# A change to a kernel

A Trainium2 kernel in raw Bass. Each change is traced through the code before it is run; then its result is given, and at the end why.

## The inputs

From the reference program:

~~~python
kernel_name = 'mk_decoder_preln_d1_seqx_r2_0d7545'
~~~

The reference program's inputs, by name, type and shape:

~~~text
x: float32 [16, 256, 512]
ctx_1024: float32 [16, 256, 512]
fside_BxSxS2_0: float32 [16, 256, 256]
L0_attn_Wr: float32 [1024, 512]
L0_attn_br: float32 [1024]
L0_attn_Wk: float32 [1024, 512]
L0_attn_bk: float32 [1024]
L0_attn_Wv: float32 [1024, 512]
L0_attn_bv: float32 [1024]
L0_attn_Wo: float32 [512, 1024]
L0_attn_bo: float32 [512]
L0_attn_time_decay: float32 [1024]
L0_attn_U: float32 [1024]
L0_xattn_Wq: float32 [512, 512]
L0_xattn_bq: float32 [512]
L0_xattn_Wk: float32 [512, 512]
L0_xattn_bk: float32 [512]
L0_xattn_Wv: float32 [512, 512]
L0_xattn_bv: float32 [512]
L0_xattn_Wo: float32 [512, 512]
L0_xattn_bo: float32 [512]
L0_ffn_W_r: float32 [512, 512]
L0_ffn_W_k: float32 [512, 512]
L0_ffn_W_v: float32 [512, 512]
L0_ffn_mu_r: float32 [512]
L0_ffn_mu_k: float32 [512]
~~~

## The kernel

This version passes the check below. Parts that the changes do not touch are left out, as marked.

~~~python
import math
from contextlib import ExitStack
import concourse.bass as bass
from concourse import mybir
F32 = mybir.dt.float32
F32R = mybir.dt.float32r
ALU = mybir.AluOpType
ACT = mybir.ActivationFunctionType
AX = mybir.AxisListType
P = 128
B, T, C = 16, 256, 512
BT = 2
# ... lines 13 to 15 left out
KC = C // P
H = 1024
HC = H // P
# ... lines 19 to 26 left out
def wait(eng, sem, value):
    if not isinstance(value, int) or value > 0:
        eng.wait_ge(sem, value)
def over_tiles(eng, body, tail=1):
# ... lines 31 to 35 left out
def is_first(i):
    return isinstance(i, int) and i == 0
def is_last(i):
    return isinstance(i, int) and i == NT - 1
def tile_of(dram, i):
    if isinstance(i, int):
        return dram[i * BT:(i + 1) * BT].rearrange("b (h p) c -> p (b h) c", p=P)
    return dram[bass.ds(i * BT, BT)].rearrange("b (h p) c -> p (b h) c", p=P)
def three(pe, out, pairs, before=None):
# ... lines 45 to 52 left out
def fold(pe, sh, a, b, banks, chunks, before=None):
    for e in chunks:
# ... lines 55 to 57 left out
        for j in (1, 0, 3, 2):
            if e == 0 and before:
                before(j)
            cols = slice(j * P, (j + 1) * P)
# ... lines 62 to 66 left out
class Shared:
    def __init__(self, nc, ctx):
        def sb(name, shape):
            return ctx.enter_context(nc.sbuf_tensor(name, shape, F32))
# ... lines 71 to 85 left out
        self.id_sb = sb("ident_sb", [P, P])
        self.xin, self.xres = sb("xin", [P, SUB, C]), sb("xres", [P, SUB, C])
        self.bcol = sb("bcol", [P, 3, KC])
        self.out_row = sb("out_row", [P, C])
        self.mu_sb = sb("mu_sb", [P, 2, KC])
        self.stats, self.mv = sb("stats", [P, SUB, 6]), sb("mv", [P, SUB, 2])
        self.rstd, self.half, self.eps = sb("rstd", [P, SUB]), sb("half", [P, SUB]), sb("eps", [P, SUB])
# ... lines 93 to 95 left out
        self.fold_hi = {m: self.slot(f"b_{m}_hi", F32R, j) for m, j in (("wq", 12), ("wk", 13), ("wv", 10), ("wo", 11))}
        self.fold_lo = {m: self.slot(f"b_{m}_lo", F32R, 2 * j) for j, m in enumerate(("wq", "wk", "wv", "wo"))}
        self.fold_high, self.wq_rest, self.wk_rest, self.fold_done, self.bias_left = (
            ctx.enter_context(nc.semaphore(n)) for n in ("fold_high", "wq_rest", "wk_rest", "fold_done", "bias_left"))
        self.qb = sb("qb", [P, KC])
        self.k_or_row = sb("k_or_row", [P, BT * (T + 2)])
        self.rk_row = self.k_or_row[:, 0:C]
        self.bqk = sb("bqk", [P, 1])
        self.bwide = self.slot("bwide", F32, 8)
# ... lines 105 to 108 left out
        self.x2_in = ctx.enter_context(nc.semaphore("x2_in"))
    def slot(self, name, dt, j, n=1):
        return self.nc.alloc_sbuf_tensor_at(name, [P, n * KC, C], dt,
                                             offset=self.slot_base + j * KC * C * 4)
def attention_pass(nc, sh, x, w_kvr, wo_t, cols, bo_b, trem, scanmask, ident, x1, cross):
    with ExitStack() as ctx:
        def sb(name, shape, dt=F32):
            return ctx.enter_context(nc.sbuf_tensor("a_" + name, shape, dt))
        def sem(name):
            return ctx.enter_context(nc.semaphore("a_" + name))
# ... lines 119 to 125 stand in the diff
        xt_lo = (sh.slot("a_xt_lo", F32R, 13), sb("xu_lo", [P, KC, N], F32R))
        bo_sb, trem_sb, mask_sb = sb("bo", [P, C]), sb("trem", [P, T]), sb("mask", [P, BT * (T + 1)])
        col = sb("col", [P, 5, HC])
        nbr, buk, negw = (sb(n, [P, HC]) for n in ("nbr", "buk", "negw"))
        shift, nmr = sb("shift", [P, 1]), sb("nmr", [P, SUB])
        eu, euv, yy = (sb(n, [P, BT, T]) for n in ("eu", "euv", "yy"))
        ee, ss, sv = (sb(n, [P, BT * (T + 1)]) for n in ("ee", "ss", "sv"))
        y_hi, y_lo = sb("y_hi", [P, 2, N], F32R), sb("y_lo", [P, 2, N], F32R)
# ... lines 134 to 136 left out
        flat = lambda a: a[:, :, :].rearrange("p b t -> p (b t)")
        ps = {m: sh.bank[j][:, :].rearrange("p (b t) -> p b t", b=BT) for j, m in enumerate(WM)}
        work, acc = sh.bank[3], sh.bank[4:]
        work3 = work[:, :].rearrange("p (b t) -> p b t", b=BT)
        def turn_bank(i, k):
# ... lines 142 to 148 stand in the diff
        mixed = {m: sem("mixed_" + m) for m in WM}
        edge_k, edge_v = sem("edge_k"), sem("edge_v")
        eu_exp, e_exp, r_exp, ln_done, rc_done, yhi_done, xhi_done, whi_done, normed = (
            sem(n) for n in ("eu_exp", "e_exp", "r_exp", "ln_done", "rc_done", "yhi_done", "xhi_done", "whi_done",
                             "normed"))
        arg_done, eu_clip, e_clip, ev_done, euv_done, s_scan, sv_scan, t_done, d_done, q_done, rd_done, y_done = (
            sem(n) for n in ("arg_done", "eu_clip", "e_clip", "ev_done", "euv_done", "s_scan", "sv_scan", "t_done",
                             "d_done", "q_done", "rd_done", "y_done"))
        xlo_done, st_done, mv_done, res_done, setup = (
            sem(n) for n in ("xlo_done", "st_done", "mv_done", "res_done", "setup"))
        bwide_done, dots_done = sem("bwide_done"), sem("dots_done")
        b_done, a_done, ylo_done, veps_done, nmean_done, rstd_made, rstd_done, bo_added, consts_set = (
# ... lines 161 to 174 stand in the diff
                body(i, 1)
                body(i + 1, 0)
            body(NT - 1, 1)
        block = ctx.enter_context(nc.Block())
        @block.sync
# ... lines 180 to 198 stand in the diff
                sp.wait_ge(res_done, i * SUB)
                sp.dma_start(tile_of(x1, i - 1), xres[:, :, :]).then_inc(stored, 16)
                sp.wait_ge(stored, i * 16)
                sp.dma_start(xres[:, :, :], tile_of(x, i)).then_inc(res_in, 16)
            for i in (NT - 1, NT):
                sp.wait_ge(res_done, i * SUB)
                sp.dma_start(tile_of(x1, i - 1), xres[:, :, :]).then_inc(stored, 16)
                if i < NT:
                    sp.wait_ge(stored, i * 16)
                    sp.dma_start(xres[:, :, :], tile_of(x, i)).then_inc(res_in, 16)
                    for m in WM:
                        sp.wait_ge(proj[m], i * HC + KC)
                    for m in ("wq", "wk", "wv", "wo"):
                        sp.dma_start(sh.fold_raw[m][:, :, :], cross[m]).then_inc(sh.fold_in, 16)
                    sp.wait_ge(turned, NT * KC)
                    sp.dma_start(xin[:, :, :], tile_of(x1, 0)).then_inc(sh.x1_in, 16)
# ... lines 215 to 217 left out
        def _(pe):
            te = nc.tensor
            def turn(i, k):
                wait(pe, normed, i * SUB + SUB)
                if not is_first(i):
                    wait(pe, xlo_done, i * KC + k)
                    wait(pe, y_done, (i - 1) * HC + 3 + k)
                for s in range(SUB):
                    last = te.transpose(turn_bank(i, k)[:, s * P:(s + 1) * P], xin[:, s, k * P:(k + 1) * P],
                                        id_sb[:, :])
                last.then_inc(turned, 1)
# ... lines 229 to 231 left out
            def project(m, i, par, c):
                g = i * HC + c
                def split(k):
                    wait(pe, xlo_done, i * KC + k + 1)
                if is_first(i):
                    pe.wait_ge(wlo_done[m], c + 1)
                wait(pe, {"k": arg_done, "v": ev_done, "r": d_done}[m], g)
                three(te, flat(ps[m]), [operands(m, par, c, k) for k in range(KC)],
                      split if c == 0 and m == "k" else None).then_inc(proj[m], 1)
            def output(i, c):
                g = i * HC + c
                if is_first(i):
                    pe.wait_ge(wlo_done["o"], c + 1)
# ... lines 245 to 262 left out
            raw = sh.fold_raw
            pe.wait_ge(consts_in, 16 * NCONST)
            for k in range(KC):
                turn(0, k)
            def body(i, par):
                for c in range(HC):
# ... lines 269 to 272 left out
                    if is_last(i) and c == HC - 1:
# ... lines 274 to 276 left out
                        bias_product(sh.bank[0][:, :], lambda e: wide(2, e),
                                     lambda e: raw["wk"][:, e, :]).then_inc(sh.bias_folded, 1)
                    if c >= LAG:
                        output(i, c - LAG)
                    elif not is_first(i):
                        output(i - 1, HC + c - LAG)
            in_pairs(pe, body)
            pe.wait_ge(ev_done, LAST)
            bias_product(sh.bank[1][:, :], lambda e: wide(0, e),
                         lambda e: raw["wq"][:, e, :]).then_inc(sh.bias_folded, 1)
            output(NT - 1, HC - 2)
            pe.wait_ge(dots_done, 1 + KC)
            one = mask_sb[:, 1:2]
            te.matmul(sh.bank[0][:, 0:1], wide(3, 0), one, start=True, stop=True).then_inc(sh.bias_folded, 1)
            pe.wait_ge(d_done, LAST)
            bias_product(sh.bank[2][:, :], lambda e: wide(1, e),
                         lambda e: raw["wo"][:, e, :]).then_inc(sh.bias_folded, 1)
# ... lines 294 to 298 left out
            fold(te, sh, "wq", "wk", sh.bank, (0,), bank_left)
            output(NT - 1, HC - 1)
            fold(te, sh, "wq", "wk", sh.bank, range(1, KC)).then_inc(sh.fold_done, 1)
        @block.scalar
        def _(act):
# ... lines 304 to 311 stand in the diff
                sc.activation(xin[:, s, :], xin[:, s, :], ACT.Identity, bias=nmr[:, s:s + 1],
                              scale=rstd[:, s:s + 1]).then_inc(normed, 1)
            def xt_high(i, par, k):
                wait(act, turned, i * KC + k + 1)
                if not is_first(i):
                    wait(act, proj["r"], (i - 1) * HC)
                sc.activation(xt_hi[par][:, k, :], turn_bank(i, k)[:, :], ACT.Copy).then_inc(xhi_done, 1)
            def leave(m, g):
# ... lines 320 to 328 left out
                sc.activation(u3[:, :, 1:], ps[m][:, :, :], ACT.Copy, scale=MIX[m]).then_inc(left[m], 1)
            def edge(m, g, done):
                act.wait_ge(mixed[m], g + 1)
                sc.activation(ps[m][:, :, T - 1:T], u3[:, :, T - 1:T], ACT.Copy).then_inc(done, 1)
            def exp_u(g, c):
# ... lines 334 to 336 left out
                sc.activation(eu[:, :, :], ps["k"][:, :, :], ACT.Exp, bias=buk[:, c:c + 1]).then_inc(eu_exp, 1)
            def exp_e(g, c):
                act.wait_ge(arg_done, g + 1)
                sc.activation(ee3[:, :, 1:], ee3[:, :, 1:], ACT.Exp, bias=col[:, 1, c:c + 1]).then_inc(e_exp, 1)
            def exp_r(g, c):
                act.wait_ge(mixed["r"], g + 1)
                sc.activation(ps["r"][:, :, 0:T - 1], ps["r"][:, :, 0:T - 1], ACT.Exp, bias=nbr[:, c:c + 1],
                              scale=-1.0).then_inc(r_exp, 1)
                sc.activation(ps["r"][:, :, T - 1:T], u3[:, :, T - 1:T], ACT.Exp, bias=nbr[:, c:c + 1],
                              scale=-1.0).then_inc(r_exp, 1)
            def log_d(g, evicted):
# ... lines 348 to 350 left out
                sc.activation(work3[:, :, :], ss3[:, :, 0:T], ACT.Ln, scale=2.0 ** -LN_SHIFT).then_inc(ln_done, 1)
            def first_reciprocal(g):
                act.wait_ge(ln_done, g + 1)
                sc.activation(work3[:, :, :], work3[:, :, :], ACT.Exp, scale=-1.0,
                              bias=shift[:, 0:1]).then_inc(rc_done, 1)
            def y_high(g, c):
                act.wait_ge(y_done, g + 1)
                wait(act, wo_done, g - 1)
                sc.activation(y_hi[:, c % 2, :], flat(yy), ACT.Copy).then_inc(yhi_done, 1)
            for s in range(SUB):
                normalise(0, s)
            for n in range(4):
# ... lines 363 to 368 stand in the diff
                for c in range(HC):
# ... lines 370 to 378 stand in the diff
                    edge("k", g, edge_k)
                    exp_u(g, c)
                    leave("v", g)
                    exp_e(g, c)
                    if back:
# ... lines 384 to 389 stand in the diff
                    exp_r(g, c)
                    k = c - 3
                    if 0 <= k < KC and ahead:
                        xt_high(i + 1, 1 - par, k)
                        log_d(g, (i + 1) * KC + k + 1)
                    else:
                        log_d(g, 0)
            def fold_split_high(e, a, b):
                for m in (a, b):
                    sc.activation(sh.fold_hi[m][:, e, :], sh.fold_raw[m][:, e, :], ACT.Copy).then_inc(sh.fold_high, 1)
# ... lines 400 to 404 left out
            y_high(LAST - 1, HC - 1)
            act.wait_ge(proj["r"], LAST)
            for e in range(KC):
                fold_split_high(e, "wv", "wo")
        @block.vector
        def _(dve):
# ... lines 411 to 417 stand in the diff
                ve.tensor_tensor(xt_lo[par][:, k, :], turn_bank(i, k)[:, :], xt_hi[par][:, k, :].bitcast(F32),
                                 ALU.subtract).then_inc(xlo_done, 1)
            def mix(m, g):
                dve.wait_ge(left[m], g + 1)
                ve.scalar_tensor_tensor(out=ps[m][:, :, 0:T - 1], in0=ps[m][:, :, 1:T], scalar=1.0 - MIX[m],
                                        in1=u3[:, :, 0:T - 1], op0=ALU.mult, op1=ALU.add).then_inc(mixed[m], 1)
            def decayed(g, c):
                dve.wait_ge(eu_exp, g + 1)
                ve.scalar_tensor_tensor(out=ee3[:, :, 1:],
                                        in0=trem_sb[:, :].unsqueeze(1).to_broadcast([P, BT, T]),
# ... lines 428 to 433 left out
            def scan_e(g):
                dve.wait_ge(e_clip, g + 1)
                ve.tensor_tensor_scan(ss[:, :], mask_sb[:, :], ee[:, :], 0.0, ALU.mult, ALU.add).then_inc(s_scan, 1)
            def weigh(g, c):
                dve.wait_ge(edge_v, g + 1)
                wait(dve, a_done, g)
                ve.scalar_tensor_tensor(out=euv[:, :, :], in0=ps["v"][:, :, :], scalar=col[:, 2, c:c + 1],
                                        in1=eu[:, :, :], op0=ALU.add, op1=ALU.mult).then_inc(euv_done, 1)
                dve.wait_ge(s_scan, g + 1)
                ve.scalar_tensor_tensor(out=ee3[:, :, 1:], in0=ps["v"][:, :, :], scalar=col[:, 2, c:c + 1],
                                        in1=ee3[:, :, 1:], op0=ALU.add, op1=ALU.mult).then_inc(ev_done, 1)
            def scan_ev(g):
                dve.wait_ge(ev_done, g + 1)
                ve.tensor_tensor_scan(sv[:, :], mask_sb[:, :], ee[:, :], 0.0, ALU.mult, ALU.add).then_inc(sv_scan, 1)
# ... lines 448 to 466 left out
            def statistics(i, s):
                if is_first(i):
                    dve.wait_ge(x0_in[s], 16)
                elif s == 0:
                    dve.wait_ge(x_in, i * 16)
                ve.bn_stats(stats[:, s, :], xin[:, s, :]).then_inc(st_done, 1)
# ... lines 473 to 475 left out
            def residual(i, subs):
                if 0 in subs:
                    wait(dve, wo_done, i * HC + HC)
                    wait(dve, bo_added, i + 1)
                for s in subs:
                    ve.tensor_tensor(xres[:, s, :], xres[:, s, :], acc[s][:, :], ALU.subtract).then_inc(res_done, 1)
# ... lines 482 to 484 left out
                statistics(0, s)
            dve.wait_ge(st_done, SUB)
            aggregate(0)
            dve.wait_ge(consts_in, 16 * NCONST)
# ... lines 489 to 496 stand in the diff
                dve.wait_ge(proj["v"], (NT - 1) * HC + KC)
                for j, b in enumerate((1, 2, 0)):
                    ve.tensor_copy(sh.bwide[:, j, :].rearrange("p (k r) -> p k r", k=KC),
                                   sh.bcol[:, b, :].unsqueeze(2).to_broadcast([P, KC, P])
                                   ).then_inc(bwide_done, 1)
                ve.tensor_tensor_reduce(out=sh.bwide[:, 3, C - KC:], in0=sh.bcol[:, 0, :],
# ... lines 503 to 505 left out
                ve.tensor_copy(sh.bwide[:, 3, 0:P], sh.bqk[:, 0:1].to_broadcast([P, P])
                               ).then_inc(bwide_done, 1)
            def body(i, par):
                for c in range(HC):
# ... lines 510 to 518 stand in the diff
                    decayed(g, c)
                    if back:
# ... lines 521 to 528 stand in the diff
                    weigh(g, c)
                    mix("r", g)
                    scan_ev(g)
                    one_plus(g)
# ... lines 533 to 538 stand in the diff
                    if c == 1:
                        if ahead:
                            dve.wait_ge(st_done, (i + 1) * SUB + SUB)
                        if not is_first(i):
                            residual(i - 1, (0, 1))
                        if ahead:
                            aggregate(i + 1)
                    if is_last(i) and c == HC - 2:
# ... lines 547 to 553 left out
            for c in range(KC):
                dve.wait_ge(dots_done, c + 1)
                ve.tensor_tensor_reduce(out=sh.bwide[:, 3, P:2 * P], in0=sh.bank[0][:, c * P:(c + 1) * P],
                                        in1=id_sb[:, :], scale=1.0, scalar=0.0, op0=ALU.mult, op1=ALU.add,
# ... lines 558 to 575 left out
        def _(pool):
            gp = nc.gpsimd
            def rstd_of(i):
                wait(pool, mv_done, i * SUB + SUB)
                wait(pool, normed, i * SUB)
                gp.tensor_tensor(rstd[:, :], mv[:, :, 1], eps[:, :], ALU.add).then_inc(veps_done, 1)
                gp.tensor_scalar(nmr[:, :], mv[:, :, 0], -1.0, None, ALU.mult).then_inc(nmean_done, 1)
                pool.wait_ge(veps_done, i + 1)
                gp.tensor_tensor(rstd[:, :], rstd[:, :], half[:, :], ALU.pow).then_inc(rstd_made, 1)
                pool.wait_ge(nmean_done, i + 1)
                pool.wait_ge(rstd_made, i + 1)
# ... lines 587 to 593 stand in the diff
                pool.wait_ge(s_scan, g + 1)
                gp.tensor_tensor(ss3[:, :, 0:T], ss3[:, :, 0:T], eu[:, :, :], ALU.add).then_inc(b_done, 1)
            def above(g):
                pool.wait_ge(euv_done, g + 1)
                pool.wait_ge(sv_scan, g + 1)
                gp.tensor_tensor(sv3[:, :, 0:T], sv3[:, :, 0:T], euv[:, :, :], ALU.add).then_inc(a_done, 1)
            def y_rest(g, c):
                pool.wait_ge(yhi_done, g + 1)
                gp.tensor_tensor(y_lo[:, c % 2, :], flat(yy), y_hi[:, c % 2, :].bitcast(F32),
                                 ALU.subtract).then_inc(ylo_done, 1)
            def add_bias(i, subs):
                if 0 in subs:
                    pool.wait_ge(res_in, i * 16 + 16)
                for s in subs:
                    last = gp.tensor_tensor(xres[:, s, :], xres[:, s, :], bo_sb[:, :], ALU.add)
                if SUB - 1 in subs:
                    last.then_inc(bo_added, 1)
            gp.memset(half[:, :], -0.5).then_inc(consts_set, 1)
            gp.memset(shift[:, :], -LN_SHIFT * math.log(2.0)).then_inc(consts_set, 1)
# ... lines 613 to 633 stand in the diff
                        add_bias(i, (c - HC + SUB,))
                if is_first(i):
                    add_bias(i, range(SUB))
            def fold_split_rest(m, e):
                pool.wait_ge(sh.fold_high, 2 * KC * (m == "wo") + 2 * e + 2)
                gp.tensor_tensor(sh.fold_lo[m][:, e, :], sh.fold_raw[m][:, e, :], sh.fold_hi[m][:, e, :].bitcast(F32),
# ... lines 640 to 643 left out
            y_rest(LAST - 1, HC - 1)
# ... lines 645 to 647 left out
            for e in range(KC):
                fold_split_rest("wo", e)
def cross_pass(nc, sh, x1, ctx_in, ctx_t, fside, x2, ffn):
    with ExitStack() as ctx:
        def sb(name, shape, dt=F32):
            return ctx.enter_context(nc.sbuf_tensor("b_" + name, shape, dt))
        def sem(name):
            return ctx.enter_context(nc.semaphore("b_" + name))
        SCALE = 1.0 / math.sqrt(32.0)
        m_hi, m_lo, l_hi, l_lo, xt_hi, xt_lo = (
            sh.slot("b_" + n, F32R, j) for n, j in (("m_hi", 1), ("m_lo", 3), ("l_hi", 5), ("l_lo", 7),
                                                    ("xt_hi", 10), ("xt_lo", 11)))
        ct, cx = sh.slot("b_ct", F32, 8), sh.slot("b_cx", F32, 9)
        out_row, id_sb, xin, xres, stats, mv, rstd, half, eps = (
            sh.out_row, sh.id_sb, sh.xin, sh.xres, sh.stats, sh.mv, sh.rstd, sh.half, sh.eps)
        qb, rk_row, bqk = sh.qb, sh.rk_row, sh.bqk
        row_product = sb("row_product", [P, C])
        q_hi, q_lo = sh.slot("b_q_hi", F32R, 12), sh.slot("b_q_lo", F32R, 13)
        ct_hi, ct_lo = sb("ct_hi", [P, KC, N], F32R), sb("ct_lo", [P, KC, N], F32R)
# ... lines 667 to 673 left out
        x_in, res_in, cx_in, ct_in, fs_in = (sem(n) for n in ("x_in", "res_in", "cx_in", "ct_in", "fs_in"))
        stored = sh.x2_stored
        fold_done, fold_left = sh.fold_done, sem("fold_left")
        turned, q_proj, sc_done, pt_done, pc_done, out_done = (
            sem(n) for n in ("turned", "q_proj", "sc_done", "pt_done", "pc_done", "out_done"))
        xhi_done, qhi_done, exp_done, pthi_done, pchi_done, cxhi_done, cthi_done, mlhi_done = (
            sem(n) for n in ("xhi_done", "qhi_done", "exp_done", "pthi_done", "pchi_done", "cxhi_done", "cthi_done",
                             "mlhi_done"))
        xlo_done, qlo_done, sc_left, mx_done, nb_done, rinv_done, ptlo_done, pclo_done, res_done = (
            sem(n) for n in ("xlo_done", "qlo_done", "sc_left", "mx_done", "nb_done", "rinv_done", "ptlo_done",
                             "pclo_done", "res_done"))
        st_done, mv_done, normed, rq_made, rq_moved = (
            sem(n) for n in ("st_done", "mv_done", "normed", "rq_made", "rq_moved"))
        veps_done, rstd_done, bo_added, cxlo_done, ctlo_done = (
            sem(n) for n in ("veps_done", "rstd_done", "bo_added", "cxlo_done", "ctlo_done"))
        fwhi_done = sem("fwhi_done")
# ... lines 690 to 704 left out
        def _(sp):
            sp.dma_start(ct[:, :, :], ct_view(0)).then_inc(ct_in, 16)
            sp.dma_start(fs[:, :, :], fs_view(0)).then_inc(fs_in, 16)
            sp.dma_start(cx[:, :, :], tile_of(ctx_in, 0)).then_inc(cx_in, 16)
            sp.wait_ge(sh.x1_stored, 16 * NT)
            sp.dma_start(xres[:, :, :], tile_of(x1, 0)).then_inc(res_in, 16)
            sp.wait_ge(turned, KC)
            sp.wait_ge(rq_made, SUB)
            sp.dma_start(xin[:, :, :], tile_of(x1, 1)).then_inc(x_in, 16)
            sp.wait_ge(turned, 2 * KC)
            sp.wait_ge(rq_made, 2 * SUB)
            sp.dma_start(xin[:, :, :], tile_of(x1, 2)).then_inc(x_in, 16)
# ... lines 717 to 722 left out
            def body(i):
                more = not is_last(i)
                if more:
                    sp.wait_ge(cxlo_done, (i + 1) * SUB)
                    sp.dma_start(cx[:, :, :], tile_of(ctx_in, i + 1)).then_inc(cx_in, 16)
                    sp.wait_ge(sc_left, i * SUB + SUB)
                    sp.dma_start(fs[:, :, :], fs_view(i + 1)).then_inc(fs_in, 16)
                if not isinstance(i, int) or i <= NT - 3:
# ... lines 731 to 733 left out
                    sp.wait_ge(turned, i * KC + 3 * KC)
                    if isinstance(i, int) and i == NT - 3:
                        sp.dma_start(xin[:, :, :], tile_of(x2, 0)).then_inc(sh.x2_in, 16)
                    else:
                        sp.dma_start(xin[:, :, :], tile_of(x1, i + 3)).then_inc(x_in, 16)
                if is_last(i):
                    sp.wait_ge(sh.ffn_turned, KC)
                    sp.dma_start(xin[:, :, :], tile_of(x2, 1)).then_inc(sh.x2_in, 16)
                sp.wait_ge(res_done, i * SUB + SUB)
                sp.dma_start(tile_of(x2, i), xres[:, :, :]).then_inc(stored, 16)
                if more:
                    sp.wait_ge(stored, i * 16 + 16)
                    sp.dma_start(xres[:, :, :], tile_of(x1, i + 1)).then_inc(res_in, 16)
            over_tiles(sp, body, 3)
        @block.tensor
        def _(pe):
# ... lines 750 to 752 left out
            def turn(i, k):
# ... lines 754 to 764 left out
                last.then_inc(turned, 1)
# ... lines 766 to 781 left out
            def query(i, c):
                early = isinstance(i, int) and i < 2
                def split(k):
# ... lines 785 to 793 left out
                three(te, bank[c % 2][:, :],
                      [((cut(m_hi, k, c), cut(m_lo, k, c)), (xt_hi[:, k, :], xt_lo[:, k, :]))
                       for k in range(KC)], split if c == 0 and early else None).then_inc(q_proj, 1)
            def scores(i, s):
                def split(k):
# ... lines 799 to 810 left out
                three(te, bank[s][:, 0:T],
                      [((cut(q_hi, k, s), cut(q_lo, k, s)), (ct_hi[:, k, keys], ct_lo[:, k, keys]))
                       for k in range(KC)], split if s == 0 and is_first(i) else None).then_inc(sc_done, 1)
# ... lines 814 to 856 left out
            fold(te, sh, "wv", "wo", acc, (KC - 1,)).then_inc(fold_done, 1)
# ... lines 858 to 893 left out
        def _(act):
            sc = nc.scalar
            def x_high(i, k):
                wait(act, turned, i * KC + k + 1)
                sc.activation(xt_hi[:, k, :], turn_bank(i, k)[:, :], ACT.Copy).then_inc(xhi_done, 1)
            def q_high(i, c):
                wait(act, q_proj, i * KC + c + 1)
                sc.activation(q_hi[:, c, :], bank[c % 2][:, :], ACT.Identity, bias=qb[:, c:c + 1]).then_inc(qhi_done, 1)
            def context_high(i, k):
                wait(act, ct_in, i * 16 + 16)
                wait(act, sc_done, i * SUB)
                sc.activation(ct_hi[:, k, :], ct[:, k, :], ACT.Copy).then_inc(cthi_done, 1)
            def context_high2(i, s):
                wait(act, cx_in, i * 16 + 16)
                wait(act, pc_done, i * KC)
                sc.activation(cx_hi[:, s, :], cx[:, s, :], ACT.Copy).then_inc(cxhi_done, 1)
            def ffn_high(m, k):
# ... lines 911 to 913 left out
                sc.activation(ffn_slots(m)[0][:, k, :], ffn_slots(m)[1][:, k, :], ACT.Copy).then_inc(fwhi_done, 1)
# ... lines 915 to 920 left out
            def probs_high(i, b):
                wait(act, pt_done, i * BT + b + 1)
                sc.activation(pt_hi[:, b, :], bank[2 + b][:, :], ACT.Copy).then_inc(pthi_done, 1)
            def pc_high(i, c):
                wait(act, pc_done, i * KC + c + 1)
                sc.activation(pc_hi[:, c, :], bank[c % 2][:, :], ACT.Copy).then_inc(pchi_done, 1)
            def leave_ffn(k):
# ... lines 928 to 930 left out
                sc.activation(sh.xt[:, k, :, 1:], bank[2 + k % 2][:, :].rearrange("p (b t) -> p b t", b=BT),
                              ACT.Copy).then_inc(sh.xt_left, 1)
            def mixed_high_ffn(k):
                act.wait_ge(sh.r_mixed, k + 1)
                act.wait_ge(sc_done, NT * SUB)
                sc.activation(sh.mr_hi[:, k, :], sh.mixed["r"][:, k, :], ACT.Copy).then_inc(sh.r_high, 1)
            def fold_high(n):
                act.wait_ge(fold_done, n // KC + 1)
                dst = (m_hi, l_hi)[n // KC][:, n % KC, :]
                sc.activation(dst, sh.bank[n][:, :], ACT.Copy).then_inc(mlhi_done, 1)
# ... lines 941 to 992 left out
        def _(dve):
            ve = nc.vector
            def rest(out, src, high, done):
                ve.tensor_tensor(out, src, high.bitcast(F32), ALU.subtract).then_inc(done, 1)
# ... lines 997 to 1028 left out
            def residual(i):
# ... lines 1030 to 1032 left out
                for s in range(SUB):
                    ve.scalar_tensor_tensor(out=xres[:, s, :], in0=acc[s][:, :], scalar=rinv[:, s:s + 1],
                                            in1=xres[:, s, :], op0=ALU.mult, op1=ALU.add).then_inc(res_done, 1)
            def statistics(i, subs=range(SUB)):
# ... lines 1037 to 1042 left out
                else:
                    wait(dve, x_in, i * 16)
                for s in subs:
                    ve.bn_stats(stats[:, s, :], xin[:, s, :]).then_inc(st_done, 1)
# ... lines 1047 to 1155 left out
            for s in range(SUB):
                ve.bn_stats(stats[:, s, :], xin[:, s, :]).then_inc(sh.ffn_stats, 1)
        @block.gpsimd
        def _(pool):
            gp = nc.gpsimd
            def rstd_of(i):
                wait(pool, mv_done, i * SUB + SUB)
                wait(pool, normed, i * SUB)
                gp.tensor_tensor(rstd[:, :], mv[:, :, 1], eps[:, :], ALU.add).then_inc(veps_done, 1)
                wait(pool, veps_done, i + 1)
                gp.tensor_tensor(rstd[:, :], rstd[:, :], half[:, :], ALU.pow).then_inc(rstd_done, 1)
# ... lines 1167 to 1180 left out
            def add_bias(i):
                wait(pool, res_in, i * 16 + 16)
# ... lines 1183 to 1194 left out
            def body(i):
# ... lines 1196 to 1200 left out
                if not is_last(i):
                    for s in range(SUB):
                        context_rest2(i + 1, s)
                    if isinstance(i, int) and i == NT - TAIL:
# ... lines 1205 to 1209 left out
                        gp.memset(sh.xt[:, :, :, 0:1], 0.0).then_inc(sh.margin, 1)
            over_tiles(pool, body, TAIL)
def ffn_pass(nc, sh, x2, x3):
    with ExitStack() as ctx:
        def sb(name, shape, dt=F32):
            return ctx.enter_context(nc.sbuf_tensor("c_" + name, shape, dt))
        def sem(name):
            return ctx.enter_context(nc.semaphore("c_" + name))
        WM = "rkv"
        w_hi, w_lo = sh.ffn_hi, sh.ffn_lo
        mu_sb, id_sb, xin, xres, stats, mv, rstd, half, eps = (
# ... lines 1221 to 1229 left out
        x_in, res_in, stored = sh.x2_in, sem("res_in"), sem("stored")
        turned, r_proj, k_proj, v_done = sh.ffn_turned, sh.r_proj, sem("k_proj"), sem("v_done")
        xt_left = sh.xt_left
        e_exp, ln_done, rc_done, relu_done, square_done, khi_done, klo_done = (
            sem(n) for n in ("e_exp", "ln_done", "rc_done", "relu_done", "square_done", "khi_done", "klo_done"))
        diffed = sh.diffed
        mix_done = {"r": sh.r_mixed, "k": sem("mix_done_k")}
        mhi_done = {"r": sh.r_high, "k": sem("mhi_done_k")}
        mlo_done = {"r": sh.r_rest, "k": sem("mlo_done_k")}
        capped, rd_done, newton, gated, res_done, odd_res = (
            sem(n) for n in ("capped", "rd_done", "newton", "gated", "res_done", "odd_res"))
        st_done = sh.ffn_stats
        mv_done, normed, veps_done, rstd_done = (sem(n) for n in ("mv_done", "normed", "veps_done", "rstd_done"))
# ... lines 1243 to 1245 left out
        def _(sp):
            sp.wait_ge(sh.x2_stored, 16 * NT)
            sp.dma_start(xres[:, :, :], tile_of(x2, 0)).then_inc(res_in, 16)
            def body(i):
                if not isinstance(i, int) or i < NT - TAIL:
                    sp.wait_ge(turned, i * KC + 2 * KC)
                    sp.dma_start(xin[:, :, :], tile_of(x2, i + 2)).then_inc(x_in, 16)
                if is_last(i):
                    for s in range(SUB):
# ... lines 1255 to 1258 left out
                        sp.dma_start(tile_of(x3, i)[:, s:s + 1, :], xres[:, s:s + 1, :]).then_inc(stored, 16)
                    sp.wait_ge(stored, (NT - 1 + SUB) * 16)
                else:
                    sp.wait_ge(res_done, i * SUB + SUB)
                    sp.dma_start(tile_of(x3, i), xres[:, :, :]).then_inc(stored, 16)
                    sp.wait_ge(stored, i * 16 + 16)
                    sp.dma_start(xres[:, :, :], tile_of(x2, i + 1)).then_inc(res_in, 16)
            over_tiles(sp, body, TAIL)
        @block.tensor
        def _(pe):
# ... lines 1269 to 1271 left out
            def turn(i, k):
# ... lines 1273 to 1277 left out
                last.then_inc(turned, 1)
# ... lines 1279 to 1288 left out
            def key(i, c):
                def split(k):
# ... lines 1291 to 1295 left out
                three(te, bank[c % 2][:, :],
                      [((cut(w_hi["k"], k, c), cut(w_lo["k"], k, c)), (m_hi["k"][:, k, :], m_lo["k"][:, k, :]))
                       for k in range(KC)], split if c == 0 else None).then_inc(k_proj, 1)
# ... lines 1299 to 1326 left out
        def _(act):
            sc = nc.scalar
            def leave(i, k):
                wait(act, turned, i * KC + k + 1)
                for m in "rk":
                    wait(act, mix_done[m], (i - 1) * KC + k + 1)
                sc.activation(xt[:, k, :, 1:], seqs(bank[2 + k % 2][:, :]), ACT.Copy).then_inc(xt_left, 1)
            def mixed_high(m, i, k):
# ... lines 1335 to 1337 left out
                sc.activation(m_hi[m][:, k, :], mixed[m][:, k, :], ACT.Copy).then_inc(mhi_done[m], 1)
            def exp_r(i, s):
                wait(act, capped, i * SUB + s + 1)
                sc.activation(gate[:, s, :], gate[:, s, :], ACT.Exp, scale=-1.0).then_inc(e_exp, 1)
            def first_reciprocal(i, s):
                wait(act, e_exp, i * SUB + s + 1)
                wait(act, res_done, (i - 1) * SUB + s + 1)
                sc.activation(grec[:, s, :], gate[:, s, :], ACT.Ln, bias=1.0).then_inc(ln_done, 1)
                wait(act, ln_done, i * SUB + s + 1)
                sc.activation(grec[:, s, :], grec[:, s, :], ACT.Exp, scale=-1.0).then_inc(rc_done, 1)
            def relu_square(i, c):
# ... lines 1349 to 1351 left out
                sc.activation(ka[:, c % 2, :], bank[c % 2][:, :], ACT.Relu).then_inc(relu_done, 1)
                wait(act, relu_done, g + 1)
                sc.activation(ka[:, c % 2, :], ka[:, c % 2, :], ACT.Square).then_inc(square_done, 1)
# ... lines 1355 to 1357 left out
                sc.activation(k_hi[:, c, :], ka[:, c % 2, :], ACT.Copy).then_inc(khi_done, 1)
# ... lines 1359 to 1377 left out
        def _(dve):
            ve = nc.vector
            def statistics(i):
                wait(dve, x_in, i * 16 + 16)
                for s in range(SUB):
                    ve.bn_stats(stats[:, s, :], xin[:, s, :]).then_inc(st_done, 1)
# ... lines 1384 to 1463 left out
        def _(pool):
            gp = nc.gpsimd
# ... lines 1466 to 1504 left out
        sh = Shared(nc, ctx)
# ... lines 1506 to 1556 left out
~~~

## The check

Each version is built for the chip and then run in the instruction-level simulator with its race detector on. The run must end, and the outputs must be finite and agree with the reference within bounds. A version can fail by a data race, a semaphore race, a deadlock, NaN or inf, wrong values, a read of memory that it has not written, or a refusal by the build. The simulator fills memory that was never written with NaN and refuses most reads of bytes that still belong to an earlier tile.

## Change 1, to the kernel above

~~~diff
--- before.py
+++ after.py
@@ -119,7 +119,12 @@
         WM = "kvr"
         w_hi = {m: sh.slot(f"a_w{m}_hi", F32R, 2 * j, 2) for j, m in enumerate(WM)}
         w_lo = {m: sh.slot(f"a_w{m}_lo", F32R, 6 + 2 * j, 2) for j, m in enumerate(WM)}
-        wo_hi, wo_lo = sb("wo_hi", [P, HC, C], F32R), sb("wo_lo", [P, HC, C], F32R)
+        w_raw = {m: sh.slot(f"a_w{m}_raw", F32, 6 + 2 * j, 2) for j, m in enumerate(WM)}
+        wo_base = -(-nc.sbuf_base // 32) * 32
+        sb("wo", [P, 2, HC, C])
+        wo_hi = nc.alloc_sbuf_tensor_at("a_wo_hi", [P, HC, C], F32R, offset=wo_base)
+        wo_lo = nc.alloc_sbuf_tensor_at("a_wo_lo", [P, HC, C], F32R, offset=wo_base + HC * C * 4)
+        wo_raw = nc.alloc_sbuf_tensor_at("a_wo_raw", [P, HC, C], F32, offset=wo_base + HC * C * 4)
         xin, xres, id_sb, stats, mv, rstd, half, eps = (
             sh.xin, sh.xres, sh.id_sb, sh.stats, sh.mv, sh.rstd, sh.half, sh.eps)
         xt_hi = (sh.slot("a_xt_hi", F32R, 12), sb("xu_hi", [P, KC, N], F32R))
@@ -142,7 +147,7 @@
             return acc[k] if is_first(i) else work
         consts_in, x_in, res_in, stored = sem("consts_in"), sem("x_in"), sem("res_in"), sh.x1_stored
         x0_in = [sem(f"x0_in{s}") for s in range(SUB)]
-        stage_in = [sem(f"stage_in{j}") for j in range(4)]
+        chunks_in = [sem(f"chunks_in{j}") for j in range(4)]
         proj = {m: sem("proj_" + m) for m in WM}
         wo_done, turned = sem("wo_done"), sem("turned")
         left = {m: sem("left_" + m) for m in WM}
@@ -161,14 +166,22 @@
             sem(n) for n in ("b_done", "a_done", "ylo_done", "veps_done", "nmean_done", "rstd_made", "rstd_done",
                              "bo_added", "consts_set"))
         wlo_done = {m: sem("wlo_done_" + m) for m in "kvro"}
-        NCONST = 5
-        STAGED = 4 * HC
+        NCONST = 4
+        AHEAD = 2
         LAST = NT * HC
         def piece(n):
             c, m = divmod(n, 4)
             if m == 3:
                 return wo_t[c], wo_hi[:, c, :], wo_lo[:, c, :]
             return w_kvr[WM[m]][c], w_hi[WM[m]][:, c, :], w_lo[WM[m]][:, c, :]
+        def raw(n):
+            c, m = divmod(n, 4)
+            return (wo_raw if m == 3 else w_raw[WM[m]])[:, c, :]
+        def group(c):
+            return c if c < 2 else 2 if c < 4 else 3
+        def wait_piece(eng, n):
+            j = group(n // 4)
+            eng.wait_ge(chunks_in[j], 64 * (1, 1, 2, 4)[j])
         def in_pairs(eng, body):
             body(0, 0)
             with eng.Fori(1, NT - 1, 2) as i:
@@ -180,19 +193,15 @@
         def _(sp):
             for s in range(SUB):
                 sp.dma_start(xin[:, s:s + 1, :], tile_of(x, 0)[:, s:s + 1, :]).then_inc(x0_in[s], 16)
-            for dst, src in ((col[:, :, :], cols), (trem_sb[:, :], trem), (mask_sb[:, :], scanmask),
-                             (id_sb[:, :], ident), (bo_sb[:, :], bo_b)):
+            for dst, src in ((id_sb[:, :], ident), (col[:, :, :], cols), (trem_sb[:, :], trem),
+                             (mask_sb[:, :], scanmask)):
                 sp.dma_start(dst, src).then_inc(consts_in, 16)
-            for n in range(STAGED):
-                if n >= 4:
-                    sp.wait_ge(wlo_done["kvro"[n % 4]], n // 4)
-                sp.dma_start(xres[:, n % 4, :], piece(n)[0]).then_inc(stage_in[n % 4], 16)
-                if n == 7:
-                    sp.wait_ge(turned, KC)
-                    sp.dma_start(xin[:, :, :], tile_of(x, 1)).then_inc(x_in, 16)
-            for m in "kvro":
-                sp.wait_ge(wlo_done[m], HC)
+            for n in range(4 * HC):
+                sp.dma_start(raw(n), piece(n)[0]).then_inc(chunks_in[group(n // 4)], 16)
+            sp.dma_start(bo_sb[:, :], bo_b).then_inc(res_in, 16)
             sp.dma_start(xres[:, :, :], tile_of(x, 0)).then_inc(res_in, 16)
+            sp.wait_ge(turned, KC)
+            sp.dma_start(xin[:, :, :], tile_of(x, 1)).then_inc(x_in, 16)
             with sp.Fori(1, NT - 1) as i:
                 sp.wait_ge(turned, i * KC + KC)
                 sp.dma_start(xin[:, :, :], tile_of(x, i + 1)).then_inc(x_in, 16)
@@ -304,8 +313,8 @@
             sc = nc.scalar
             sc.preload_act_table_set(TABLES)
             def split_high(n):
-                act.wait_ge(stage_in[n % 4], 16 * (n // 4 + 1))
-                sc.activation(piece(n)[1], xres[:, n % 4, :], ACT.Copy).then_inc(whi_done, 1)
+                wait_piece(act, n)
+                sc.activation(piece(n)[1], raw(n), ACT.Copy).then_inc(whi_done, 1)
             def normalise(i, s):
                 if s == 0:
                     act.wait_ge(rstd_done, i + 1)
@@ -363,6 +372,8 @@
                 split_high(n)
             for k in range(KC):
                 xt_high(0, 0, k)
+            for n in range(4, 4 * AHEAD):
+                split_high(n)
             act.wait_ge(setup, 4)
             act.wait_ge(consts_set, 3)
             def body(i, par):
@@ -370,9 +381,6 @@
                     g = i * HC + c
                     back = c > 0 or not is_first(i)
                     ahead = not is_last(i)
-                    if is_first(i) and c < HC - 1:
-                        for m in range(4):
-                            split_high(4 * (c + 1) + m)
                     leave("k", g)
                     if back:
                         first_reciprocal(g - 1)
@@ -384,6 +392,9 @@
                         y_high(g - 1, (c - 1) % HC)
                     edge("v", g, edge_v)
                     leave("r", g)
+                    if is_first(i) and c < HC - AHEAD:
+                        for m in range(4):
+                            split_high(4 * (c + AHEAD) + m)
                     if c == 2 and ahead:
                         for s in range(SUB):
                             normalise(i + 1, s)
@@ -411,7 +422,7 @@
             ve = nc.vector
             def split_rest(n):
                 dve.wait_ge(whi_done, n + 1)
-                ve.tensor_tensor(piece(n)[2], xres[:, n % 4, :], piece(n)[1].bitcast(F32),
+                ve.tensor_tensor(piece(n)[2], raw(n), piece(n)[1].bitcast(F32),
                                  ALU.subtract).then_inc(wlo_done["kvro"[n % 4]], 1)
             def xt_rest(i, par, k):
                 wait(dve, xhi_done, i * KC + k + 1)
@@ -489,8 +500,10 @@
             ve.tensor_scalar(nbr[:, :], col[:, 0, :], -1.0, None, ALU.mult).then_inc(setup, 1)
             ve.tensor_tensor(buk[:, :], col[:, 1, :], col[:, 4, :], ALU.add).then_inc(setup, 1)
             ve.tensor_scalar(negw[:, :], col[:, 3, :], 0.0, -1.0, ALU.max, ALU.mult).then_inc(setup, 1)
+            split_rest(0)
             for k in range(KC):
                 xt_rest(0, 0, k)
+            split_rest(4)
             dve.wait_ge(setup, 4)
             def wide_biases():
                 dve.wait_ge(sh.bias_in, 32)
@@ -510,9 +523,6 @@
                     g = i * HC + c
                     back = c > 0 or not is_first(i)
                     ahead = not is_last(i)
-                    split = is_first(i) and c < HC - 1
-                    if split:
-                        split_rest(4 * (c + 1))
                     mix("k", g)
                     if back:
                         quotient(g - 1)
@@ -521,8 +531,6 @@
                         refine(g - 1)
                     if c == 2 and not is_first(i):
                         residual(i - 1, (2, 3))
-                    if split:
-                        split_rest(4 * (c + 1) + 3)
                     mix("v", g)
                     clip(g)
                     scan_e(g)
@@ -533,6 +541,8 @@
                     if 3 <= c < 3 + KC and ahead:
                         xt_rest(i + 1, 1 - par, c - 3)
                     denominator(g)
+                    if is_first(i) and c < HC - AHEAD:
+                        split_rest(4 * (c + AHEAD))
                     if c < 2 and ahead:
                         statistics(i + 1, 2 * c)
                         statistics(i + 1, 2 * c + 1)
@@ -587,7 +597,7 @@
                 gp.tensor_tensor(nmr[:, :], nmr[:, :], rstd[:, :], ALU.mult).then_inc(rstd_done, 1)
             def split_rest(n):
                 pool.wait_ge(whi_done, n + 1)
-                gp.tensor_tensor(piece(n)[2], xres[:, n % 4, :], piece(n)[1].bitcast(F32),
+                gp.tensor_tensor(piece(n)[2], raw(n), piece(n)[1].bitcast(F32),
                                  ALU.subtract).then_inc(wlo_done["kvro"[n % 4]], 1)
             def below(g):
                 pool.wait_ge(eu_clip, g + 1)
@@ -613,21 +623,19 @@
             gp.memset(eps[:, :], LN_EPS).then_inc(consts_set, 1)
             pool.wait_ge(consts_set, 3)
             rstd_of(0)
-            for n in range(4):
-                split_rest(n)
-            pool.wait_ge(consts_in, 16 * NCONST)
+            for n in range(1, 4 * AHEAD):
+                if n % 4:
+                    split_rest(n)
             def body(i, par):
                 for c in range(HC):
                     g = i * HC + c
-                    split = is_first(i) and c < HC - 1
-                    if split:
-                        split_rest(4 * (c + 1) + 1)
                     below(g)
                     above(g)
                     if c > 0 or not is_first(i):
                         y_rest(g - 1, (c - 1) % HC)
-                    if split:
-                        split_rest(4 * (c + 1) + 2)
+                    if is_first(i) and c < HC - AHEAD:
+                        for m in range(1, 4):
+                            split_rest(4 * (c + AHEAD) + m)
                     if c == 1 and not is_last(i):
                         rstd_of(i + 1)
                     if c >= HC - SUB and not is_first(i):
~~~

### Trace

1. Hunks in order.
- 119: `w_raw` aliases the `w_lo` slots 6..11 as F32. One `sb("wo")` of 32 KiB replaces `wo_hi`/`wo_lo`, with `wo_hi`, `wo_lo`, `wo_raw` placed by address and `wo_raw` on `wo_lo`.
- 142: `stage_in` becomes `chunks_in`, four semaphores.
- 161: `NCONST` 5 to 4, `AHEAD = 2`, helpers `raw`, `group`, `wait_piece`.
- 180: sync queue loads constants without `bo_sb`, then 32 raw pieces; `bo_sb` and the first `xres` tile both increment `res_in`; `x_in` for tile 1 moves later.
- 304, 363, 370, 384: scalar splits wait on `chunks_in`, read `raw(n)`, run two chunks ahead and move after `leave("r", g)`.
- 411, 489, 510, 521, 533: vector does rest 0 and 4 in the prologue and one per chunk after `denominator(g)`.
- 587, 613: pool reads `raw(n)`, does rests 1..3 and 5..7 in the prologue, loses its `consts_in` wait, and does three per chunk in the body.

2. Addresses. `wo_base` rounds `sbuf_base` up to 32; `wo_hi` takes HC*C*4 = 16384 bytes, and `wo_lo`/`wo_raw` the next 16384. `[P, 2, HC, C]` is 32768 bytes, so the views fit if the tensor itself begins at `wo_base`; how the allocator aligns is not printed, but rounding to 32 is written for it. The bytes were already spent by the two old tensors, so growth is small. The three k, v, r raw views cover slots 6..11, below `xt_hi` at 12 and `xt_lo` at 13.

3. In-place rest. `tensor_tensor(piece(n)[2], raw(n), hi.bitcast(F32), subtract)` writes the bytes it reads, same pattern, element for element. The Trainium skill warns of partial overlap under the 2-port mode of a single-source copy; this has full overlap and two sources, and `tensor_tensor` has no 2-port mode. Does anything else read raw after that? `split_high(n)` does, and the rest waits `whi_done, n + 1`, so the scalar read is complete first. PE reads `w_lo` only after `wlo_done`.

4. Raw arrival. Pieces 0..3 go to group 0 (64), 4..7 to group 1 (64), 8..15 to group 2 (128), 16..31 to group 3 (256). `wait_piece` waits 64, 64, 128, 256: each time the full total of the group. So no partial count is taken; several DMAs share a semaphore, but only the full sum is waited on. Closed by `64 * (1, 1, 2, 4)[j]`.

5. Split counts. Scalar order: 0..3, then 4..7, then at c = 0 pieces 8..11, c = 3 pieces 20..23, c = 5 pieces 28..31; c = 6, 7 none. `whi_done` therefore reaches n + 1 after piece n. Vector rests: 0, 4, then 8 (c = 0) to 28 (c = 5): eight increments of `wlo_done["k"]`. Pool: m = 1, 2, 3 each eight in order. Every `wlo_done` has one engine, so `c + 1` names the right chunk.

6. Could the new order lock? The scalar splits in c wait only on loads. They sit before `exp_r`, and vector's `split_rest(4 * (c + 2))` after `denominator(g)` waits for splits that need only `leave("r", g)`, whose producers are `mix("v", g)`, which precedes it on vector, `edge("v", g, edge_v)`, which precedes `leave("r", g)` on scalar, and the projection on PE, which waits on `d_done, g`. Pool waits on the same splits after `above(g)`. PE at c = 2 needs pieces 8..10, whose highs follow `leave("r", 0)` and whose rests follow chunk 0 work. No cycle is visible in the printed lines.

7. Constants. PE and vector wait `16 * NCONST` = 64, the total of identity, `col`, `trem` and `mask`; identity is still in it. `col` on scalar is behind `setup, 4`, which follows vector's wait. The name `raw` inside PE is a local bound to `sh.fold_raw`; scalar, vector and pool see the function.

8. Pool lost `pool.wait_ge(consts_in, 16 * NCONST)`. What did it guard? Pool's reading of `bo_sb` in `add_bias`. Its load now has `.then_inc(res_in, 16)`. The next line is `sp.dma_start(xres[:, :, :], tile_of(x, 0)).then_inc(res_in, 16)`, with no wait between. So `res_in` goes 0 to 32 from two DMAs in flight together.

9. The consumer: `pool.wait_ge(res_in, i * 16 + 16)`. Is it altered? The hunks before and after it are -587/+597 and -613/+623: offset +10 at both, and no hunk between, so it stands. For i = 0 it waits 16 while 32 is coming. The Trainium skill says each DMA's sixteen engines post +1 separately, completions are not FIFO per issuing engine, and two DMAs sharing one semaphore let a partial mix fill the count. So 16 can be met by `bo_sb` alone, by `xres` alone, or by part of each; `add_bias(0, range(SUB))` needs both.

10. Later tiles. After tile i is loaded `res_in` is 16 * (i + 2). For i = 1 the wait is 32, already met by `bo_sb` and tile 0; tile 1's load would bring 48. So `add_bias(1, (0,))` at c = 4 has no wait on the load of tile 1 into `xres`, nor on the store of tile 0 before it. For a middle trip i = 4: wait 80, reached once tile 3 loaded (16 * 5). Last, i = 7: wait 128, reached after tile 6. Every tile is one load short. Does another wait order it? `add_bias` prints none, so pool's read and write of `xres[:, 0, :]` is unordered with the DMA. In time the load may land before c = 4, so values could still come out right, but no order exists.

11. Remaining places. Moving `x_in` behind the raw loads still follows `wait_ge(turned, KC)`, so `xin` is free; vector's `statistics(1, ...)` waits `x_in, 16`. `xres` has no staging readers now, so the tile 0 load needs no wait. These close.

12. Weighing. One defect has two faces: a `res_in` threshold that two concurrent DMAs' increments can meet in different ways (i = 0), and `xres` accesses unordered with loads (all tiles). The wait at i = 0 is met first in program order, before any tile 1 access, and is ambiguous on every schedule. The unordered `xres` access is the next candidate, should the detector judge the memory rather than the count. Forecast: a semaphore race on `res_in`, with a data race on `xres` as the alternative.

Verdict before the run: it fails with a semaphore race (chance of passing: 4 in 100).

### Result

The version failed with a data race.

~~~text
RaceCondition: Single-core race (core 0)
READ(xres) without proper synchronization with prior op WRITE(xres) that updates a_res_in to 48, but this READ only waited on a_res_in >= 32. The prior op is SDMA packets on HWDGE queue of SP (qSPDynamicHW) engines 0,1,2,3,4,5,6,7,8,9,10,11,12,13,14,15 (#45 on engine 0).
Prior Instruction I-176 :  SP DMACopy out=[dt.float32@xres_set:[[2048, 128], [512, 4], [1, 512]], R64[SP_bcreg0_lo:SP_bcreg0_hi]] in=[dt.float32@in_x_set:R[SP_tmp_174][[512, 128], [65536, 4], [1, 512]], R64[SP_bcreg0_lo:SP_bcreg0_hi]] queue=qSPDynamicHW mode=Copy oob_is_err=True cce_op=AluOpType.bypass single_packet=False ant_dge_precooked=True  update:S[a_res_in]+=16
Current Instruction I-5040 :  PL TensorTensor wait:S[a_res_in]>=R[Pool_tmp_5037] out=[dt.float32@xres_set:[[2048, 128], [1, 512]]] in=[dt.float32@xres_set:[[2048, 128], [1, 512]], dt.float32@a_bo_set:[[512, 128], [1, 512]]] op=AluOpType.add 
~~~

## Trying a fix

Step 10 found it: `a_res_in` reaches 48 with tile 1's load (I-176), while pool's `add_bias` (I-5040) waits for 32. The `bo_sb` load raised every total by 16. The repair must count it in the wait, which also requires both loads at tile 0.

~~~diff
--- before.py
+++ after.py
@@ -614,5 +614,5 @@
             def add_bias(i, subs):
                 if 0 in subs:
-                    pool.wait_ge(res_in, i * 16 + 16)
+                    pool.wait_ge(res_in, i * 16 + 32)
                 for s in subs:
                     last = gp.tensor_tensor(xres[:, s, :], xres[:, s, :], bo_sb[:, :], ALU.add)
~~~

The wait becomes 32 for tile 0, the full sum of both loads, and 48 for tile 1, the exact total after I-176. Tile i's load brings 16 * (i + 2), so no wait asks for too much. The next load follows `res_done`, which follows `bo_added`, so no later increment is unordered with the wait. No semaphore or space is added. The risk is a fault elsewhere in the reordered splits that this race hid. Chance of passing: 90 in 100.

The patched version passed the check.

The passing run confirms the repaired count. Counting the `bo_sb` load in the wait is one repair, not the only one: a semaphore of its own for that load, with a wait on it in Pool, would restore the old totals on `res_in`. The patched version was not run on a chip. The patch cures the fault: Pool now waits for tile i's load, an order that the bias addition needs. It keeps every part of the change and gives up only a start before that load. The printed code shows no other place to mend: the vector's `residual` waits on `bo_added`, and that increment follows Pool's wait.

## Why change 1 failed

The deciding rule is that a wait for at least a count covers a load only when the count cannot be reached without all of that load's own increments, unless some other order already puts the load before the wait. Here 32 is reached by `bo_sb` and tile 0, without tile 1's load.

In the passing kernel `bo_b` was counted on `consts_in`, and Pool waited `16 * NCONST` there, so `i * 16 + 16` matched the tile loads.

A chip would be exposed too (not run): Pool may add the bias to old bytes, or the load may overwrite the biased rows.

The trace in hindsight. Step 12 went wrong. Step 10 had found the reported pair, "32, already met by `bo_sb` and tile 0; tile 1's load would bring 48", but step 12 put i = 0 first as "ambiguous on every schedule". Step 9 counted the increments at i = 0 and did not ask whether another wait orders tile 0's load before `add_bias(0, range(SUB))`.

The printed code has such a path. That call ends `body(0, 0)`, after `rstd_of(1)` at c == 1, which waits on `mv_done`. Vector first waits on `x_in`, and sync issues that load after tile 0's `xres` load. The Trainium skill on DMA says a semaphore increment lands after every earlier write of its SDMA engine, and 128-partition copies use all 16. So i = 0 is likely ordered; the lines that increment `mv_done` are left out. If it is, step 12's "(all tiles)" is also too wide, since tile 0's load then comes before Pool's access.

For i = 1 the path fails: `xin` tile 2 is loaded before `xres` tile 1.

The other candidate named, the shared count at i = 0, cannot arise in the patched version, which waits for the full 32.

To carry over. When a load is moved onto a semaphore that a loop already counts, recompute every threshold on it, for the first, the middle and the last trips. Before ranking one trip as the fault, look for another order of its load before the consumer, such as a later load on the same queue and the same DMA engines that the consumer has indirectly waited for.
